# A change to a kernel

A Trainium2 kernel in raw Bass. Each change is traced through the code before it is run; then its result is given, and at the end why.

## The inputs

The reference program's inputs, by name, type and shape:

~~~text
x: float32 [2, 2048, 512]
ctx_512: float32 [2, 154, 256]
L0_xattn_Wq: float32 [512, 512]
L0_xattn_Wkv: float32 [1024, 256]
L0_xattn_Wo: float32 [512, 512]
L0_ffn_W_fc: float32 [2048, 512]
L0_ffn_W_proj: float32 [512, 2048]
L1_xattn_Wq: float32 [512, 512]
L1_xattn_bq: float32 [512]
L1_xattn_Wk: float32 [256, 512]
L1_xattn_bk: float32 [512]
L1_xattn_Wv: float32 [256, 512]
L1_xattn_bv: float32 [512]
L1_ffn_CB: float32 [512, 512]
L1_ffn_SCB: float32 [512]
L1_ffn_bias: float32 [512]
~~~

## The kernel

This version passes the check below. Parts that the changes do not touch are left out, as marked.

~~~python
from contextlib import ExitStack
import concourse.bass as bass
import numpy as np
from concourse import mybir
from concourse.alu_op_type import AluOpType as ALU
ACT = mybir.ActivationFunctionType
AX_X = mybir.AxisListType.X
F32 = mybir.dt.float32
F32R = mybir.dt.float32r
P = 128
D = 512
BATCH, SEQ = 2, 2048
ROWS = BATCH * SEQ
CTX, CTXD = 154, 256
HEADS, HD = 16, 32
FF = 2048
KT = D // P
T = 4
CH = T * P
# ... lines 20 to 27 left out
def spike_thresholds():
    one, beta = np.float32(LIF_THRESHOLD), np.float32(LIF_BETA)
    def count(y):
# ... lines 31 to 46 left out
def neurons(nc, dve, part, y, count, x_rows, lif_step, out_ready, earlier, y_copied=None):
    thresholds = spike_thresholds()
    first = 2 * (part // 3)
    for s in range(2 * (part % 3), 2 * (part % 3) + 2):
        for t in (first, first + 1):
            c, j = count[:, t % 2], t % 2
# ... lines 53 to 59 left out
            elif s < LIF_STEPS:
                dve.wait_ge(lif_step, pair + (2 * s - 1 + j))
                nc.vector.scalar_tensor_tensor(out=c, in0=y[:, t], scalar=thresholds[s], in1=c,
                                               op0=ALU.is_gt, op1=ALU.add).then_inc(lif_step, 1)
            else:
                dve.wait_ge(lif_step, pair + (2 * LIF_STEPS - 1 + j))
                nc.vector.scalar_tensor_tensor(out=x_rows[:, t], in0=c, scalar=1.0 / LIF_STEPS,
                                               in1=x_rows[:, t], op0=ALU.mult, op1=ALU.add).then_inc(out_ready, 1)
# ... lines 68 to 74 stand in the diff
    GC = GH * CTX
    NB = -(-GC // P)
    size = [min(P, GC - b * P) for b in range(NB)]
    PT_RING = NG
    SCALE = HD ** -0.5
    with ExitStack() as ctx:
        def sb(name, shape, dt=F32):
            return ctx.enter_context(nc.sbuf_tensor(name, shape, dt))
        def bank(name, shape):
            return ctx.enter_context(nc.psum_tensor(name, shape, F32))
        def sem(name):
            return ctx.enter_context(nc.semaphore("a_" + name))
        wq_hi, wq_lo = sb("wq_hi", [P, KT, D], F32R), sb("wq_lo", [P, KT, D], F32R)
# ... lines 88 to 94 stand in the diff
        probs = sb("probs_a", [P, 2, T, GC])
        pt_hi, pt_lo = sb("pta_hi", [P, PT_RING, CH], F32R), sb("pta_lo", [P, PT_RING, CH], F32R)
# ... lines 97 to 104 left out
        flat = probs[:].rearrange("p a t c -> p a (t c)")
        ctx_rep = [flat[:, b, 0:KC * GC].rearrange("p (k c) -> p k c", k=KC) for b in range(BATCH)]
        wk_sb, wv_sb = (flat[:, b, KC * GC:KC * (GC + D)].rearrange("p (k n) -> p k n", k=KC) for b in range(2))
        heads_of = [range(b * P // CTX, (b * P + size[b] - 1) // CTX + 1) for b in range(NB)]
# ... lines 109 to 111 left out
        psum_q, psum_o = bank("psum_q", [P, CH]), bank("psum_o_a", [P, CH])
# ... lines 113 to 117 left out
        v_filled, v_hi_done, v_lo_done = sem("v_filled"), sem("v_hi_done"), sem("v_lo_done")
# ... lines 119 to 122 left out
        tr_filled, tr_free = sem("tr_filled"), sem("tr_free")
        wo_filled, wo_free = sem("wo_filled"), sem("wo_free")
        q_filled, q_hi_done, q_lo_done = sem("q_filled"), sem("q_hi_done"), sem("q_lo_done")
        o_hi_done, o_lo_done = sem("o_hi_done"), sem("o_lo_done")
        pt_hi_done, pv_done = sem("pt_hi_done"), sem("pv_done")
# ... lines 128 to 133 stand in the diff
        def after(n, m, par):
            return (n + 1, m + par, 1 - par)
# ... lines 136 to 151 left out
        def is_chunk(n, number):
            return isinstance(n, int) and n == number
# ... lines 154 to 163 left out
        def use_xt(n, t):
            if is_chunk(n, 0):
                return t
            return (n - 1) * TR_USES + (step_start[NG - 1] + 2 * t + 1)
# ... lines 168 to 172 left out
        def v_bank(j):
# ... lines 174 to 180 left out
        def _(sp):
            def load_ln(c, t):
                n, m, par = c
                sp.dma_start(x_ln[:, t], x_view[par, m, t]).then_inc(ln_loaded[t % 2], 16)
            def load_res(c, t):
                n, m, par = c
                if not (isinstance(n, int) and 2 * n + t // 2 == 0):
                    sp.wait_ge(x_stored[t % 2], (n * 2 + t // 2) * 16)
                sp.dma_start(x_res[:, t % 2], x_view[par, m, t]).then_inc(res_loaded[t % 2], 16)
            def load_weights(js):
                for j in js:
                    if j >= 2:
                        sp.wait_ge(w_lo_done, j - 1)
                    src = wq_t[:, j] if j < KT else wo_t[:, j - KT]
                    sp.dma_start(x_res[:, j % 2], src).then_inc(raw_loaded[j % 2], 16)
            for t in range(2):
                load_ln((0, 0, 0), t)
            def load_keys(b, h, loaded):
                sp.dma_start(ctx_rep[b][:, :, h * CTX:(h + 1) * CTX],
                             ctx_t[:, :, b * CTX:(b + 1) * CTX]).then_inc(loaded, 16)
            for b in range(BATCH):
                load_keys(b, 0, ctx_loaded)
            sp.dma_start(wk_sb, wk_t).then_inc(ctx_loaded, 16)
# ... lines 204 to 207 left out
            sp.dma_start(wv_sb, wv_t).then_inc(rep_loaded[0], 16)
# ... lines 209 to 212 left out
            def residual(c):
# ... lines 214 to 216 left out
                for t in range(T):
# ... lines 218 to 221 left out
                    sp.dma_start(o_view[par, m, t], x_res[:, t % 2]).then_inc(x_stored[t % 2], 16)
                    if t + 2 < T:
                        load_res(c, t + 2)
            def body(c, first, last):
                if not last:
                    for t in range(T):
                        sp.wait_ge(tr_filled, use_xt(c[0], t) + 1)
# ... lines 229 to 234 stand in the diff
                else:
                    residual(before(*c))
            chunks(sp, body)
# ... lines 238 to 243 stand in the diff
            pool.wait_ge(consts_set, 1)
            nc.gpsimd.affine_select(out=ident[:], in_=ident[:], compare_op=ALU.not_equal, fill=1.0,
# ... lines 246 to 250 left out
            def inverse_std(n, t):
                q = n * T + t
                wait_apart(pool, mean_var_done, q + 1, spare)
                nc.gpsimd.tensor_scalar(var_eps[:, t:t + 1], mean_var[:, t, 1:2], EPS, None,
                                        ALU.add).then_inc(var_eps_done, 1)
# ... lines 256 to 258 left out
            def zero_v(b):
                for half in (v_hi, v_lo):
                    nc.gpsimd.memset(half[:, b].bitcast(F32), 0.0).then_inc(v_zeroed, 1)
            def weights_lo(lo, hi, js):
                for j in js:
                    pool.wait_ge(w_hi_done, j + 1)
                    nc.gpsimd.tensor_tensor(lo[:, j % KT], x_res[:, j % 2], hi[:, j % KT].bitcast(F32),
                                            ALU.subtract).then_inc(w_lo_done, 1)
# ... lines 267 to 269 left out
            nc.gpsimd.affine_select(out=mask[:], in_=mask[:], compare_op=ALU.is_ge, fill=0.0, base=0,
                                    pattern=[[P, NB], [-CTX, GH]], channel_multiplier=1).then_inc(consts_set, 1)
            pool.wait_ge(consts_set, 5)
            nc.gpsimd.affine_select(out=mask[:], in_=mask[:], compare_op=ALU.is_ge, fill=0.0, base=CTX - 1,
                                    pattern=[[-P, NB], [CTX, GH]], channel_multiplier=-1).then_inc(consts_set, 1)
# ... lines 275 to 291 left out
        def _(act):
            def x_hi(n, t):
                act.wait_ge(tr_filled, use_xt(n, t) + 1)
# ... lines 295 to 297 left out
            def group_hi(filled, count, out, in_, done):
                act.wait_ge(filled, count)
                nc.scalar.copy(out, in_).then_inc(done, 1)
            def weights_hi(hi, js):
                for j in js:
                    act.wait_ge(raw_loaded[j % 2], 16 * (j // 2 + 1))
                    nc.scalar.copy(hi[:, j % KT], x_res[:, j % 2]).then_inc(w_hi_done, 1)
            def values_hi(j):
# ... lines 306 to 308 left out
                for h in heads_of[blk]:
                    cols = slice(h * HD, (h + 1) * HD)
                    nc.scalar.activation(v_hi[rows, b, :, blk, cols], v_source(j)[rows, :, cols], ACT.Copy,
                                         scale=mask[rows, blk, h:h + 1]).then_inc(v_hi_done, 1)
# ... lines 313 to 332 left out
            def p_hi(c, g, b):
# ... lines 334 to 336 left out
                act.wait_ge(tr_filled, use_pt(c[0], g, b) + 1)
                nc.scalar.copy(pt_hi[0:size[b], pt_slot(g, b)], psum_tr[0:size[b], tr_bank(use_pt, c[0], g, b)]).then_inc(pt_hi_done, 1)
            def exps(c, g, t):
                s = c[0] * (NG * T) + (g * T + t)
                act.wait_ge(bias_done, s + 1)
                for h in range(GH):
                    ins = nc.scalar.activation(probs[:, g % 2, t, h * CTX:(h + 1) * CTX],
                                               psum_s[:, t % 2, h // 2, (h % 2) * CTX:(h % 2 + 1) * CTX], ACT.Exp,
                                               bias=bias_max[:, t, h:h + 1], scale=SCALE,
# ... lines 346 to 383 left out
        def _(dve):
            def ln_stats(n, t):
# ... lines 386 to 389 left out
                nc.vector.bn_stats(stats[:, t], x_ln[:, t]).then_inc(stats_done, 1)
                wait_apart(dve, stats_done, q + 1, spare)
                nc.vector.bn_aggr(mean_var[:, t], stats[:, t]).then_inc(mean_var_done, 1)
            def ln_apply(n, t):
                dve.wait_ge(rstd_done, n * T + (t + 1))
                nc.vector.tensor_scalar(x_ln[:, t], x_ln[:, t], mean_var[:, t, 0:1], rstd[:, t:t + 1],
                                        ALU.subtract, ALU.mult).then_inc(xn_ready, 1)
            def x_lo(n, t):
# ... lines 398 to 400 left out
                nc.vector.tensor_tensor(xt_lo[:, :, cols], psum_tr[:, bank].rearrange("p (k c) -> p k c", k=KT),
                                        xt_hi[:, :, cols].bitcast(F32), ALU.subtract).then_inc(tr_free, 1)
            def group_lo(hi_done, G, out, in_, hi, done):
                dve.wait_ge(hi_done, G + 1)
                nc.vector.tensor_tensor(out, in_, hi.bitcast(F32), ALU.subtract).then_inc(done, 1)
# ... lines 406 to 411 left out
            for h in range(GH):
                rows = slice(h * HD, (h + 1) * HD)
                dve.wait_ge(k_hi_done, BATCH * (h + 1))
                for b in range(BATCH):
                    nc.vector.tensor_tensor(k_lo[rows, b, :, h * CTX:(h + 1) * CTX],
                                            psum_s[rows, :, :, b * CTX:(b + 1) * CTX].rearrange("p a c n -> p (a c) n"),
                                            k_hi[rows, b, :, h * CTX:(h + 1) * CTX].bitcast(F32),
                                            ALU.subtract).then_inc(k_lo_done, 1)
# ... lines 420 to 422 left out
            def values_lo(j):
                b, blk = j // NB, j % NB
                rows = slice(0, size[blk])
                dve.wait_ge(v_hi_done, v_pieces(j + 1))
                for h in heads_of[blk]:
                    cols = slice(h * HD, (h + 1) * HD)
                    nc.vector.scalar_tensor_tensor(out=v_lo[rows, b, :, blk, cols], in0=v_source(j)[rows, :, cols],
                                                   scalar=mask[rows, blk, h:h + 1],
                                                   in1=v_hi[rows, b, :, blk, cols].bitcast(F32),
                                                   op0=ALU.mult, op1=ALU.subtract).then_inc(v_lo_done, 1)
# ... lines 433 to 437 left out
            def p_lo(c, g, b):
# ... lines 439 to 441 left out
                nc.vector.tensor_tensor(pt_lo[0:size[b], slot], psum_tr[0:size[b], tr_bank(use_pt, c[0], g, b)],
                                        pt_hi[0:size[b], slot].bitcast(F32), ALU.subtract).then_inc(tr_free, 1)
# ... lines 444 to 514 left out
        def _(pe):
# ... lines 516 to 518 left out
            def x_transposes(n, t):
# ... lines 520 to 524 left out
                mm.then_inc(tr_filled, 1)
# ... lines 526 to 541 left out
            def v_block(j):
# ... lines 543 to 545 left out
                if 2 <= j < NB:
                    pe.wait_ge(v_lo_done, v_pieces(j - 1))
                elif j >= NB + 2:
                    pe.wait_ge(v_lo_done, v_pieces(j - 2))
# ... lines 550 to 557 left out
            pe.wait_ge(v_lo_done, v_pieces(NB - 1))
# ... lines 559 to 561 left out
            pe.wait_ge(k_lo_done, BATCH * GH)
# ... lines 563 to 577 left out
            def p_transposes(c, g, b):
# ... lines 579 to 585 left out
                mm.then_inc(tr_filled, 1)
# ... lines 587 to 599 left out
            def wo_product(c, t, groups=range(NG)):
# ... lines 601 to 617 left out
                if groups[-1] == NG - 1:
                    mm.then_inc(tr_filled if t < 2 else wo_filled, 1)
            def body(c, first, last):
                n = c[0]
                for g in range(NG):
# ... lines 623 to 626 left out
                    for t in range(T):
                        if t + 1 < T:
                            scores(c, g, t + 1)
                        if g == NG - 1 and not first:
                            half = range(NG // 2) if t % 2 == 0 else range(NG // 2, NG)
# ... lines 632 to 647 left out
                    if first and g == 0:
                        v_block(2 * NB - 1)
                        pe.wait_ge(v_lo_done, 2 * PIECES)
                    if g == NG - 1 and not last:
                        if not first:
                            pe.wait_ge(wo_free, n * 2)
                        pe.wait_ge(tr_free, use_xt(after(*c)[0], T - 1) + 1)
# ... lines 655 to 666 left out
            p_transposes(end, 0, NB - 1)
            values(end, 0, NB - 2)
# ... lines 669 to 675 stand in the diff
            return ctx.enter_context(nc.sbuf_tensor(name, shape, dt))
        def sem(name):
            return ctx.enter_context(nc.semaphore("b_" + name))
        wfc_hi = sb("wfc_hi", [P, NF, KT, P], F32R)
        wfc_lo = sb("wfc_lo", [P, NF, KT, P], F32R)
        wpr_hi = sb("wpr_hi", [P, NF, D], F32R)
# ... lines 682 to 688 stand in the diff
        h_lo = sb("h_lo", [P, 2, CH], F32R)
        stats = sb("stats", [P, T, 6])
# ... lines 691 to 697 left out
        psum_fc = ctx.enter_context(nc.psum_tensor("psum_fc", [P, 2, CH], F32))
        psum_y = ctx.enter_context(nc.psum_tensor("psum_y", [P, T, D], F32))
        psum_xt = ctx.enter_context(nc.psum_tensor("psum_xt", [P, 2, KT * P], F32))
# ... lines 701 to 707 stand in the diff
        xn_ready = sem("xn_ready")
        xt_filled = sem("xt_filled")
# ... lines 710 to 717 left out
        x_view = x_in.rearrange("(n t p) d -> n p t d", p=P, t=T)
        o_view = x_out.rearrange("(n t p) d -> n p t d", p=P, t=T)
        W_TILES = 2 * NF
        def w_tile(j):
            f = j // 2
            if j % 2 == 0:
                flat = lambda w: w[:, f, :, :].rearrange("p k n -> p (k n)")
                return w_fc[:, f, :], flat(wfc_hi), flat(wfc_lo)
            return w_proj[:, f, :], wpr_hi[:, f, :], wpr_lo[:, f, :]
# ... lines 727 to 730 left out
                    body(i * 2 + (u - 1), (u + 1) % 2, False, False)
            body(NCH - 1, 1, False, True)
# ... lines 733 to 742 stand in the diff
                sp.dma_start(raw[:, j % T, :], w_tile(j)[0]).then_inc(raw_loaded[j % T], 16)
            def body(n, par, first, last):
                if not first and not last:
                    sp.wait_ge(x_stored, 16 * T * n)
                    sp.dma_start(x_rows[1 - par][:], x_view[n + 1]).then_inc(x_loaded, 16)
                for t in range(0 if last else T):
                    sp.wait_ge(out_ready, T * n + t + 1)
# ... lines 750 to 755 stand in the diff
            pool.wait_ge(ident_ready, 1)
            nc.gpsimd.affine_select(out=ident[:], in_=ident[:], compare_op=ALU.not_equal, fill=1.0,
# ... lines 758 to 763 left out
            def weights_lo(f):
                for j in (2 * f, 2 * f + 1):
                    pool.wait_ge(w_hi_done, j + 1)
                    _, hi, lo = w_tile(j)
                    nc.gpsimd.tensor_tensor(lo, raw[:, j % T, :], hi.bitcast(F32), ALU.subtract).then_inc(w_lo_done, 1)
# ... lines 769 to 771 left out
            def body(n, par, first, last):
                for f in range(NF):
# ... lines 774 to 778 left out
                    nc.gpsimd.tensor_tensor(h_lo[:, f % 2], relu[:, f % 2], h_hi[:, f % 2].bitcast(F32),
                                            ALU.subtract).then_inc(h_lo_done, 1)
            chunks(pool, body)
        @block.scalar
        def _(act):
# ... lines 784 to 787 left out
            def weights_hi(f):
                for j in (2 * f, 2 * f + 1):
                    act.wait_ge(raw_loaded[j % T], 16 * (j // T + 1))
                    nc.scalar.copy(w_tile(j)[1], raw[:, j % T, :]).then_inc(w_hi_done, 1)
# ... lines 792 to 800 left out
            def h_second(n, f):
# ... lines 802 to 804 left out
                nc.scalar.copy(h_hi[:, f % 2], relu[:, f % 2]).then_inc(h_hi_done, 1)
            def copy_y(n):
                act.wait_ge(proj_done, NF * (n + 1))
                for t in range(T):
                    nc.scalar.copy(y[:, t], psum_y[:, t]).then_inc(y_copied, 1)
# ... lines 810 to 824 left out
                    copy_y(n)
            chunks(act, body)
# ... lines 827 to 834 stand in the diff
                done = T * n + T + 6 * n
                dve.wait_ge(stat_step, done)
                nc.vector.tensor_tensor(moments[:, 0], mean_e, mean_o, ALU.add).then_inc(stat_step, 1)
                nc.vector.tensor_tensor(moments[:, 1], mean_e, mean_o, ALU.subtract).then_inc(stat_step, 1)
                nc.vector.tensor_tensor(moments[:, 2], m2_e, m2_o, ALU.add).then_inc(stat_step, 1)
                dve.wait_ge(stat_step, done + 2)
                nc.vector.scalar_tensor_tensor(out=moments[:, 3], in0=moments[:, 1], scalar=D / 4.0,
# ... lines 842 to 844 left out
                nc.vector.tensor_tensor(moments[:, 4], moments[:, 3], moments[:, 2], ALU.add).then_inc(stat_step, 1)
                dve.wait_ge(stat_step, done + 6)
                nc.vector.tensor_scalar(var_eps[:], moments[:, 4], 1.0 / D, EPS, ALU.mult, ALU.add).then_inc(var_ready, 1)
            def ln_apply(n, par, t):
                if t == 0:
                    dve.wait_ge(rstd_done, n + 1)
                if not (isinstance(n, int) and T * n + t < 2):
                    dve.wait_ge(xt_filled, T * n + t - 1)
                nc.vector.tensor_scalar(xn[:, t % 2], x_rows[par][:, t], mean[:, t:t + 1],
                                        rstd[:, t:t + 1], ALU.subtract, ALU.mult).then_inc(xn_ready, 1)
            def x_lo(n, par, t):
                dve.wait_ge(xt_hi_done, T * n + t + 1)
                cols = slice(t * P, (t + 1) * P)
                nc.vector.tensor_tensor(xt_lo[:, par, :, cols],
                                        psum_xt[:, t % 2].rearrange("p (k c) -> p k c", k=KT),
                                        xt_hi[:, par, :, cols].bitcast(F32), ALU.subtract).then_inc(xt_lo_done, 1)
# ... lines 861 to 892 left out
        def _(pe):
# ... lines 894 to 920 left out
            def body(n, par, first, last):
                for f in range(NF):
# ... lines 923 to 930 left out
                        hidden(n + 1, 1 - par, 0)
                    if f == 0 and not first:
# ... lines 933 to 939 stand in the diff
    NT = ROWS // P
    LAST_LAG = 6
    with ExitStack() as ctx:
        def sb(name, shape, dt=F32):
            return ctx.enter_context(nc.sbuf_tensor(name, shape, dt))
        def bank(name, shape):
            return ctx.enter_context(nc.psum_tensor(name, shape, F32))
# ... lines 947 to 956 stand in the diff
        bqk = sb("bqk", [P, BATCH * CTX])
        bqk_hi, bqk_lo = sb("bqk_hi", [P, BATCH * CTX], F32R), sb("bqk_lo", [P, BATCH * CTX], F32R)
        v_rows = sb("v_rows", [HK, 2, D])
        v_hi, v_lo = sb("v_hi", [HK, BATCH, 2, D], F32R), sb("v_lo", [HK, BATCH, 2, D], F32R)
        cb_raw = sb("cb_raw", [P, KT, D])
        cb_hi, cb_lo = sb("cb_hi", [P, KT, D], F32R), sb("cb_lo", [P, KT, D], F32R)
# ... lines 963 to 968 left out
        xn = [sb(f"xn{a}", [P, 2, D]) for a in (1, 2)]
# ... lines 970 to 972 left out
        probs = sb("probs", [P, 2, CTX])
        pt_hi, pt_lo = sb("pt_hi", [HK, 2, 2, P], F32R), sb("pt_lo", [HK, 2, 2, P], F32R)
        scaled = sb("scaled", [P, 2, D])
        psum_xt = [bank(f"psum_xt{a}", [P, KT, P]) for a in (1, 2)]
# ... lines 977 to 984 stand in the diff
        bqk_step, scb_ready = sem("bqk_step"), sem("scb_ready")
        m_hi_done, v_biased = sem("m_hi_done"), sem("v_biased")
        v_hi_done, v_lo_done = sem("v_hi_done"), sem("v_lo_done")
        cb_hi_done, cb_lo_done = sem("cb_hi_done"), sem("cb_lo_done")
        x_loaded, x_stored = sem("x_loaded"), sem("x_stored")
# ... lines 990 to 1002 left out
        x_view = x_in.rearrange("(b i s p) d -> b i p s d", b=BATCH, s=2, p=P)
        o_view = x_out.rearrange("(b i s p) d -> b i p s d", b=BATCH, s=2, p=P)
        slots = x_all[:].rearrange("p (m b) d -> p m b d", b=BATCH)
        def steps(engine, step):
            begin, end = 7, NT - 1
            known = lambda q: isinstance(q, int)
# ... lines 1009 to 1015 left out
        def v_groups(g):
            return {0: (0, 1), 1: (2,), 2: (3,)}.get(g, ()) if isinstance(g, int) else ()
        def free(engine, sem, q, ring):
            if isinstance(q, int):
# ... lines 1020 to 1023 left out
        block = ctx.enter_context(nc.Block())
        @block.sync
        def _(sp):
# ... lines 1027 to 1034 stand in the diff
            sp.dma_start(bv_rows[:], bv.broadcast_to([P, D])).then_inc(v_loaded, 16)
            sp.dma_start(cb_raw[:], cb_t).then_inc(cb_loaded, 16)
            for dst, src in ((bias_rows, bias), (scb_rows, scb)):
                sp.dma_start(dst[:], src.broadcast_to([P, D])).then_inc(rows_loaded, 16)
            for m in range(1, NT // 4):
                sp.wait_ge(x_loaded, 32 * m)
                if m == 2:
                    for t in range(T):
                        sp.wait_ge(last_ready, t + 1)
                        sp.dma_start(x_in[ROWS - CH + t * P:ROWS - CH + (t + 1) * P], last_rows[:, t]
# ... lines 1045 to 1048 left out
            with sp.Fori(0, NT // 4) as m:
                sp.wait_ge(out_ready, m * 4 + 4)
                for b in range(BATCH):
                    sp.dma_start(o_view[b, m], slots[:, bass.ds(m * 2, 2), b]).then_inc(x_stored, 16)
            sp.wait_ge(x_stored, 32 * (NT // 4))
        @block.gpsimd
        def _(pool):
# ... lines 1056 to 1062 left out
            def inverse_std(a, q, par):
                wait_apart(pool, mean_var_done[a], q + 1, spare)
                nc.gpsimd.tensor_scalar(var_eps[a][:, par:par + 1], mean_var[a][:, par, 1:2], EPS, None,
                                        ALU.add).then_inc(var_eps_done[a], 1)
                pool.wait_ge(var_eps_done[a], q + 1)
                nc.gpsimd.tensor_tensor(rstd[a][:, par:par + 1], var_eps[a][:, par:par + 1], minus_half[:],
                                        ALU.pow).then_inc(rstd_done[a], 1)
# ... lines 1070 to 1075 stand in the diff
                                            ALU.subtract).then_inc(cb_lo_done, 1)
                if isinstance(g, int) and g == KT + 1:
                    pool.wait_ge(rows_loaded, 32)
                if has(g - 5):
                    wait_apart(pool, xn_ready[1], g - 4, spare)
                    nc.gpsimd.tensor_tensor(x_all[:, g - 5], x_all[:, g - 5], bias_rows[:], ALU.add).then_inc(biased, 1)
                if has(g - 3):
                    inverse_std(1, g - 3, (r + 1) % 2)
                if has(g - 6):
                    pool.wait_ge(biased, g - 5)
                    wait_apart(pool, scaled_done, g - 5, spare)
                    nc.gpsimd.tensor_tensor(x_all[:, g - 6], scaled[:, r % 2], x_all[:, g - 6], ALU.add).then_inc(out_ready, 1)
            steps(pool, step)
        @block.scalar
# ... lines 1090 to 1096 stand in the diff
            def step(g, r, has):
                if has(g):
                    free(act, s_filled, g, 2)
                    copy_hi(xt_filled[0], g, xt_hi[0][:, r % 2], psum_xt[0][:], xt_hi_done[0])
                for j in v_groups(g):
                    act.wait_ge(v_biased, j + 1)
                    nc.scalar.copy(v_hi[:, j // 2, j % 2], v_rows[:, j % 2]).then_inc(v_hi_done, 1)
                if isinstance(g, int) and 1 <= g <= KT:
                    act.wait_ge(cb_loaded, 16)
                    nc.scalar.copy(cb_hi[:, g - 1], cb_raw[:, g - 1]).then_inc(cb_hi_done, 1)
# ... lines 1107 to 1109 left out
                if has(g - 1):
# ... lines 1111 to 1114 left out
                    nc.scalar.activation(probs[:, par], psum_s[:], ACT.Exp, bias=minus_max[:, par:par + 1],
# ... lines 1116 to 1121 left out
        def _(dve):
            dve.wait_ge(consts_set, 4)
# ... lines 1124 to 1135 stand in the diff
            for e in range(1, KT):
                dve.wait_ge(bqk_step, e)
                nc.vector.scalar_tensor_tensor(out=bqk[:], in0=k_t[:, e], scalar=bq_sb[:, e:e + 1], in1=bqk[:],
                                               op0=ALU.mult, op1=ALU.add).then_inc(bqk_step, 1)
            dve.wait_ge(bqk_step, KT)
            nc.vector.tensor_copy(bqk_hi[:], bqk[:]).then_inc(bqk_step, 1)
            dve.wait_ge(bqk_step, KT + 1)
            nc.vector.tensor_tensor(bqk_lo[:], bqk[:], bqk_hi[:].bitcast(F32), ALU.subtract).then_inc(bqk_step, 1)
# ... lines 1144 to 1150 stand in the diff
                if j == 0:
                    dve.wait_ge(v_loaded, 32)
# ... lines 1153 to 1163 stand in the diff
                                        ALU.subtract).then_inc(xt_lo_done[a], 1)
            def ln_apply(a, q, par):
                dve.wait_ge(rstd_done[a], q + 1)
                free(dve, xt_filled[a], q, 2)
                nc.vector.tensor_scalar(xn[a][:, par], x_all[:, q], mean_var[a][:, par, 0:1],
                                        rstd[a][:, par:par + 1], ALU.subtract, ALU.mult).then_inc(xn_ready[a], 1)
            def step(g, r, has):
                even, odd = r % 2, (r + 1) % 2
                if has(g + 1):
                    free(dve, xn_ready[0], g + 1, 2)
                    if r == 3:
                        wait_apart(dve, x_loaded, (g + 1) * 8 + 32, spare)
                    else:
                        free(dve, stats_done[0], g + 1, 1)
                        dve.sem_inc(spare, 1)
                    nc.vector.bn_stats(stats[0][:, odd], x_all[:, g + 1]).then_inc(stats_done[0], 1)
# ... lines 1180 to 1188 stand in the diff
                    v_group(j)
                if has(g - 1):
# ... lines 1191 to 1194 left out
                if has(g - 2):
                    dve.wait_ge(pt_hi_done, g - 1)
                    nc.vector.tensor_tensor(pt_lo[:, even], psum_pt[:], pt_hi[:, even].bitcast(F32),
                                            ALU.subtract).then_inc(pt_lo_done, 1)
# ... lines 1199 to 1203 left out
                if has(g - 3):
                    dve.wait_ge(inv_done, g - 2)
                    dve.wait_ge(o_filled, g - 2)
                    nc.vector.scalar_tensor_tensor(out=x_all[:, g - 3], in0=psum_o[:], scalar=inv_sum[:, odd:odd + 1],
                                                   in1=x_all[:, g - 3], op0=ALU.mult, op1=ALU.add).then_inc(x_mid, 1)
# ... lines 1209 to 1218 left out
                if isinstance(g, int) and g == 3:
                    dve.wait_ge(rows_loaded, 32)
                    nc.vector.tensor_scalar(scb_rows[:], scb_rows[:], 1.0 / 127.0, None, ALU.mult).then_inc(scb_ready, 1)
                if isinstance(g, int) and g == 6:
                    dve.wait_ge(scb_ready, 1)
                if has(g - 6):
# ... lines 1225 to 1230 stand in the diff
            def prep_group(out, pairs):
# ... lines 1232 to 1257 stand in the diff
                free(pe, xt_lo_done[a], q, 1)
                for k in range(KT):
# ... lines 1260 to 1263 left out
            def step(g, r, has):
# ... lines 1265 to 1267 left out
                for j in v_groups(g):
                    v_group(j)
                if isinstance(g, int) and g == 1:
                    pe.wait_ge(prep_read, 2 * KT)
                    pe.wait_ge(bqk_step, KT + 2)
                if isinstance(g, int) and g in (3, 4):
                    pe.wait_ge(v_lo_done, 2 * (g - 2))
                if isinstance(g, int) and g == 6:
# ... lines 1276 to 1285 left out
                if has(g - 2):
                    pe.wait_ge(exp_done, g - 1)
                    free(pe, pt_lo_done, g - 2, 1)
                    for half in range(2):
                        mm = nc.tensor.transpose(psum_pt[:, half], probs[:, even, half * HK:(half + 1) * HK], ident[:])
                    mm.then_inc(pt_filled, 1)
                if has(g - 3):
                    pe.wait_ge(pt_lo_done, g - 2)
                    free(pe, x_mid, g - 3, 1)
                    for half in range(2):
                        mm = split_matmul(nc, psum_o[:], (pt_hi[:, odd, half], pt_lo[:, odd, half]),
                                          (v_hi[:, odd, half], v_lo[:, odd, half]), half == 0, half == 1)
# ... lines 1298 to 1300 left out
                if has(g - 6):
                    pe.wait_ge(xt_lo_done[1], g - 5)
                    free(pe, scaled_done, g - 6, 1)
                    for k in range(KT):
                        mm = split_matmul(nc, psum_f[:], (xt_hi[1][:, even, k], xt_lo[1][:, even, k]),
                                          (cb_hi[:, k], cb_lo[:, k]), k == 0, k == KT - 1)
                    mm.then_inc(f_filled, 1)
            steps(pe, step)
# ... lines 1309 to 1322 stand in the diff
    from concourse import mybir as _mybir
    from concourse.bass_utils import run_bass_kernel_spmd as _run
    g = {k: _np.asarray(v) for k, v in inputs.items()}
    def tiles(w):
        return w.reshape(-1, 128, w.shape[-1]).transpose(1, 0, 2)
# ... lines 1328 to 1330 left out
    arrays = {
        "x": g["x"].reshape(ROWS, D),
        "ctx_t": tiles(g["ctx_512"].reshape(BATCH * CTX, CTXD).T),
        "wq0_t": tiles(g["L0_xattn_Wq"].T), "wk0_t": tiles(w_kv[:D].T), "wv0_t": tiles(w_kv[D:].T),
        "wo0_t": tiles(g["L0_xattn_Wo"].T),
        "w_fc": g["L0_ffn_W_fc"].T.reshape(KT, P, NF, P).transpose(1, 2, 0, 3).reshape(P, NF, KT * P),
        "w_proj": tiles(g["L0_ffn_W_proj"].T),
        "wq1_t": tiles(g["L1_xattn_Wq"].T), "bq1": column(g["L1_xattn_bq"]),
        "wk1": tiles(g["L1_xattn_Wk"]), "bk1": column(g["L1_xattn_bk"]),
        "wv1": tiles(g["L1_xattn_Wv"]), "bv1": g["L1_xattn_bv"].reshape(1, D),
        "cb_t": tiles(g["L1_ffn_CB"].T),
# ... lines 1342 to 1353 left out
~~~

## The check

Each version is built for the chip and then run in the instruction-level simulator with its race detector on. The run must end, and the outputs must be finite and agree with the reference within bounds. A version can fail by a data race, a semaphore race, a deadlock, NaN or inf, wrong values, a read of memory that it has not written, or a refusal by the build. The simulator fills memory that was never written with NaN and refuses most reads of bytes that still belong to an earlier tile.

## Change 1, to the kernel above

~~~diff
--- before.py
+++ after.py
@@ -68,7 +68,7 @@
 def wait_apart(engine, sem, value, spare):
     engine.wait_ge(sem, value)
     engine.sem_inc(spare, 1)
-def multi_head_attention(nc, x_in, x_out, ctx_t, wq_t, wk_t, wv_t, wo_t):
+def multi_head_attention(nc, x_in, x_out, ctx_t, wq_t, wk_t, wv_t, wo_t, first_rows):
     KC = CTXD // P
     NG = HEADS * HD // P
     GH = P // HD
@@ -88,7 +88,7 @@
         wo_hi, wo_lo = sb("wo_hi", [P, NG, D], F32R), sb("wo_lo", [P, NG, D], F32R)
         k_hi, k_lo = sb("k_hi", [P, BATCH, NG, GC], F32R), sb("k_lo", [P, BATCH, NG, GC], F32R)
         v_hi, v_lo = sb("va_hi", [P, BATCH, NG, NB, P], F32R), sb("va_lo", [P, BATCH, NG, NB, P], F32R)
-        x_ln = sb("x_ln", [P, T, D])
+        x_ln = first_rows
         x_res = sb("x_res", [P, 2, D])
         xt_hi, xt_lo = sb("xta_hi", [P, KT, CH], F32R), sb("xta_lo", [P, KT, CH], F32R)
         q_hi, q_lo = sb("q_hi", [P, 2, CH], F32R), sb("q_lo", [P, 2, CH], F32R)
@@ -128,6 +128,7 @@
         s_filled, max_done, bias_done = sem("s_filled"), sem("max_done"), sem("bias_done")
         exp_done, inv_done, probs_ready = sem("exp_done"), sem("inv_done"), sem("probs_ready")
         res_loaded, x_stored = [sem("res_loaded0"), sem("res_loaded1")], [sem("x_stored0"), sem("x_stored1")]
+        first_loaded = sem("first_loaded")
         spare = sem("spare")
         x_view = x_in.rearrange("(b m t p) d -> b m t p d", b=BATCH, t=T, p=P)
         o_view = x_out.rearrange("(b m t p) d -> b m t p d", b=BATCH, t=T, p=P)
@@ -229,6 +230,10 @@
                         if t >= 2:
                             sp.wait_ge(ln_loaded[t % 2], (after(*c)[0] * 2 + 1) * 16)
                         load_ln(after(*c), t)
+                else:
+                    for t in range(2):
+                        sp.wait_ge(x_stored[t], 16 * T // 2)
+                    sp.dma_start(x_ln[:], o_view[0, 0].rearrange("t p d -> p t d")).then_inc(first_loaded, 16)
                 if first:
                     load_weights(range(KT + 2, 2 * KT))
                     sp.wait_ge(w_lo_done, 2 * KT)
@@ -238,6 +243,7 @@
             residual((NCH - 1, NCH // 2 - 1, 1))
             for parity in range(2):
                 sp.wait_ge(x_stored[parity], 16 * NCH * T // 2)
+            sp.wait_ge(first_loaded, 16)
         @block.gpsimd
         def _(pool):
             nc.gpsimd.memset(ident[:], 0.0).then_inc(consts_set, 1)
@@ -669,7 +675,7 @@
             values(end, 0, NB - 1)
             for t in range(T):
                 wo_product(before(*end), t)
-def spiking_ffn(nc, x_in, x_out, w_fc, w_proj, y, count, last_rows):
+def spiking_ffn(nc, x_in, x_out, w_fc, w_proj, y, count, first_rows, last_rows, next_loads):
     XT_STEP = 11
     with ExitStack() as ctx:
         def sb(name, shape, dt=F32):
@@ -682,7 +688,7 @@
         wpr_lo = sb("wpr_lo", [P, NF, D], F32R)
         xt_hi = sb("xt_hi", [P, 2, KT, CH], F32R)
         xt_lo = sb("xt_lo", [P, 2, KT, CH], F32R)
-        x_rows = [sb("x_rows", [P, T, D]), last_rows]
+        x_rows = [first_rows, last_rows]
         xn = sb("xn", [P, 2, D])
         relu = sb("relu", [P, 2, CH])
         h_hi = sb("h_hi", [P, 2, CH], F32R)
@@ -701,7 +707,7 @@
         ident_ready = sem("ident_ready")
         raw_loaded = [sem(f"raw_loaded{i}") for i in range(4)]
         w_hi_done, w_lo_done = sem("w_hi_done"), sem("w_lo_done")
-        x_loaded, x_stored = sem("x_loaded"), sem("x_stored")
+        x_loaded, x_stored, next_loaded = sem("x_loaded"), sem("x_stored"), sem("next_loaded")
         stat_step = sem("stat_step")
         rstd_done = sem("rstd_done")
         var_ready = sem("var_ready")
@@ -733,10 +739,8 @@
         block = ctx.enter_context(nc.Block())
         @block.sync
         def _(sp):
-            sp.dma_start(x_rows[0][:], x_view[0]).then_inc(x_loaded, 16)
             for j in range(W_TILES):
                 if j == T:
-                    sp.wait_ge(x_loaded, 16)
                     sp.dma_start(x_rows[1][:], x_view[1]).then_inc(x_loaded, 16)
                 if j >= T:
                     sp.wait_ge(w_lo_done, j - T + 1)
@@ -750,6 +754,9 @@
                     sp.dma_start(o_view[n, :, t], x_rows[par][:, t]).then_inc(x_stored, 16)
             chunks(sp, body)
             sp.wait_ge(x_stored, 16 * T * (NCH - 1))
+            for part, source in next_loads:
+                sp.dma_start(part, source).then_inc(next_loaded, 16)
+            sp.wait_ge(next_loaded, 16 * len(next_loads))
         @block.gpsimd
         def _(pool):
             nc.gpsimd.memset(ident[:], 0.0).then_inc(ident_ready, 1)
@@ -827,8 +834,8 @@
         @block.vector
         def _(dve):
             def ln_stats(n, par, t):
-                if t == 0:
-                    dve.wait_ge(x_loaded, 16 * (n + 1))
+                if t == 0 and not (isinstance(n, int) and n == 0):
+                    dve.wait_ge(x_loaded, 16 * n)
                 nc.vector.bn_stats(stats[:, t], x_rows[par][:, t]).then_inc(stat_step, 1)
             def ln_variance(n):
                 mean_e, m2_e, mean_o, m2_o = (stats[:, :, c] for c in (1, 2, 4, 5))
@@ -933,7 +940,7 @@
                         pe.wait_ge(y_copied, T * n)
                     project(n, f)
             chunks(pe, body)
-def single_head_attention_and_linear(nc, x_in, x_out, ctx_t, wq_t, bq, wk, bk, wv, bv, cb_t, scb, bias,
+def single_head_attention_and_linear(nc, x_in, x_out, ctx_sb, wq_t, bq_sb, wk_sb, bk_sb, wv, bv, cb_t, scb, bias,
                                      y, count, last_rows):
     KC = CTXD // P
     HK = CTX // 2
@@ -947,10 +954,8 @@
         def sem(name):
             return ctx.enter_context(nc.semaphore("c_" + name))
         x_all = sb("x_all", [P, NT, D])
-        ctx_sb = sb("ctx_sb", [P, KC, BATCH * CTX])
-        wk_sb, wv_sb = sb("wk_sb", [P, KC, D]), sb("wv_sb", [P, KC, D])
+        wv_sb = sb("wv_sb", [P, KC, D])
         wq_sb = sb("wq_sb", [P, KT, D])
-        bq_sb, bk_sb = sb("bq_sb", [P, KT]), sb("bk_sb", [P, KT])
         bv_rows, bias_rows, scb_rows = sb("bv_rows", [P, D]), sb("bias_rows", [P, D]), sb("scb_rows", [P, D])
         k_t = sb("k_t", [P, KT, BATCH * CTX])
         m_hi, m_lo = sb("m_hi", [P, KT, BATCH * CTX], F32R), sb("m_lo", [P, KT, BATCH * CTX], F32R)
@@ -977,8 +982,10 @@
         psum_s, psum_pt = bank("psum_s", [P, CTX]), bank("psum_pt", [HK, 2, P])
         psum_o, psum_f = bank("psum_o", [P, D]), bank("psum_f", [P, D])
         psum_prep = bank("psum_prep", [P, 2, D])
+        prep_bank = [psum_prep[:, 0], psum_prep[:, 1], psum_f[:], psum_o[:]]
+        v_bank = [prep_bank[j % 3] for j in range(2 * BATCH)]
         lif_step, last_ready, last_stored = sem("lif_step"), sem("last_ready"), sem("last_stored")
-        k_loaded, wq_loaded, v_loaded = sem("k_loaded"), sem("wq_loaded"), sem("v_loaded")
+        wq_loaded, v_loaded = sem("wq_loaded"), sem("v_loaded")
         cb_loaded, rows_loaded = sem("cb_loaded"), sem("rows_loaded")
         consts_set, ones_ready = sem("consts_set"), sem("ones_ready")
         prep_filled, prep_read = sem("prep_filled"), sem("prep_read")
@@ -1027,8 +1034,6 @@
             def load(m):
                 for b in range(BATCH):
                     sp.dma_start(slots[:, 2 * m:2 * m + 2, b], x_view[b, m]).then_inc(x_loaded, 16)
-            for dst, src in ((ctx_sb, ctx_t), (wk_sb, wk), (bk_sb, bk), (bq_sb, bq)):
-                sp.dma_start(dst[:], src).then_inc(k_loaded, 16)
             sp.dma_start(wq_sb[:], wq_t).then_inc(wq_loaded, 16)
             load(0)
             sp.dma_start(wv_sb[:], wv).then_inc(v_loaded, 16)
@@ -1070,6 +1075,10 @@
             def step(g, r, has):
                 if has(g + 1):
                     inverse_std(0, g + 1, (r + 1) % 2)
+                for j in v_groups(g):
+                    pool.wait_ge(v_hi_done, j + 1)
+                    nc.gpsimd.tensor_tensor(v_lo[:, j // 2, j % 2], v_rows[:, j % 2],
+                                            v_hi[:, j // 2, j % 2].bitcast(F32), ALU.subtract).then_inc(v_lo_done, 1)
                 if isinstance(g, int) and 1 <= g <= KT:
                     pool.wait_ge(cb_hi_done, g)
                     nc.gpsimd.tensor_tensor(cb_lo[:, g - 1], cb_raw[:, g - 1], cb_hi[:, g - 1].bitcast(F32),
@@ -1090,7 +1099,7 @@
         def _(act):
             for k in range(KT):
                 act.wait_ge(prep_filled, KT + k + 1)
-                nc.scalar.copy(m_hi[:, k], psum_prep[:, k % 2, 0:BATCH * CTX]).then_inc(m_hi_done, 1)
+                nc.scalar.copy(m_hi[:, k], prep_bank[k][:, 0:BATCH * CTX]).then_inc(m_hi_done, 1)
             def copy_hi(filled, q, out, in_, done):
                 act.wait_ge(filled, q + 1)
                 nc.scalar.copy(out, in_).then_inc(done, 1)
@@ -1124,12 +1133,10 @@
             nc.vector.tensor_copy(ones_r[:], ones[:]).then_inc(ones_ready, 1)
             def last_neurons(part):
                 neurons(nc, dve, part, y, count, last_rows, lif_step, last_ready, 0)
-            for part in range(2):
-                last_neurons(part)
-            dve.wait_ge(k_loaded, 64)
+            last_neurons(0)
             for e in range(KT):
                 dve.wait_ge(prep_filled, e + 1)
-                nc.vector.tensor_scalar(k_t[:, e], psum_prep[:, e % 2, 0:BATCH * CTX], bk_sb[:, e:e + 1], None,
+                nc.vector.tensor_scalar(k_t[:, e], prep_bank[e][:, 0:BATCH * CTX], bk_sb[:, e:e + 1], None,
                                         ALU.add).then_inc(prep_read, 1)
             dve.wait_ge(prep_read, KT)
             nc.vector.tensor_scalar(bqk[:], k_t[:, 0], bq_sb[:, 0:1], None, ALU.mult).then_inc(bqk_step, 1)
@@ -1144,7 +1151,7 @@
             def products_lo():
                 for k in range(KT):
                     dve.wait_ge(m_hi_done, k + 1)
-                    nc.vector.tensor_tensor(m_lo[:, k], psum_prep[:, k % 2, 0:BATCH * CTX], m_hi[:, k].bitcast(F32),
+                    nc.vector.tensor_tensor(m_lo[:, k], prep_bank[k][:, 0:BATCH * CTX], m_hi[:, k].bitcast(F32),
                                             ALU.subtract).then_inc(prep_read, 1)
             def v_group(j):
                 half = j % 2
@@ -1153,11 +1160,8 @@
                 if j >= 2:
                     dve.wait_ge(v_lo_done, j - 1)
                 dve.wait_ge(prep_filled, 2 * KT + j + 1)
-                nc.vector.tensor_tensor(v_rows[:, half], psum_prep[0:HK, half], bv_rows[0:HK], ALU.add
+                nc.vector.tensor_tensor(v_rows[:, half], v_bank[j][0:HK], bv_rows[0:HK], ALU.add
                                         ).then_inc(v_biased, 1)
-                dve.wait_ge(v_hi_done, j + 1)
-                nc.vector.tensor_tensor(v_lo[:, j // 2, half], v_rows[:, half], v_hi[:, j // 2, half].bitcast(F32),
-                                        ALU.subtract).then_inc(v_lo_done, 1)
             def x_lo(a, q, par):
                 dve.wait_ge(xt_hi_done[a], q + 1)
                 nc.vector.tensor_tensor(xt_lo[a][:, par], psum_xt[a][:], xt_hi[a][:, par].bitcast(F32),
@@ -1180,9 +1184,8 @@
                     wait_apart(dve, stats_done[0], g + 2, spare)
                     nc.vector.bn_aggr(mean_var[0][:, odd], stats[0][:, odd]).then_inc(mean_var_done[0], 1)
                 if isinstance(g, int) and g == 0:
+                    last_neurons(1)
                     products_lo()
-                if isinstance(g, int) and 0 <= g < 4:
-                    last_neurons(2 + g)
                 if has(g):
                     x_lo(0, g, even)
                 for j in v_groups(g):
@@ -1225,6 +1228,8 @@
                     free(dve, out_ready, g - 6, 2)
                     dve.wait_ge(f_filled, g - 5)
                     nc.vector.tensor_tensor(scaled[:, even], psum_f[:], scb_rows[:], ALU.mult).then_inc(scaled_done, 1)
+                if isinstance(g, int) and 0 <= g < 4:
+                    last_neurons(2 + g)
             steps(dve, step)
         @block.tensor
         def _(pe):
@@ -1232,26 +1237,21 @@
                 for k, (stat, mov) in enumerate(pairs):
                     mm = nc.tensor.matmul(out, stat, mov, start=(k == 0), stop=(k == len(pairs) - 1))
                 mm.then_inc(prep_filled, 1)
-            pe.wait_ge(k_loaded, 64)
             for e in range(KT):
-                if e >= 2:
-                    pe.wait_ge(prep_read, e - 1)
-                prep_group(psum_prep[:, e % 2, 0:BATCH * CTX],
+                prep_group(prep_bank[e][:, 0:BATCH * CTX],
                            [(wk_sb[:, k, e * P:(e + 1) * P], ctx_sb[:, k]) for k in range(KC)])
             pe.wait_ge(wq_loaded, 16)
             pe.wait_ge(prep_read, KT)
             for d in range(KT):
-                if d >= 2:
-                    pe.wait_ge(prep_read, KT + d - 1)
-                prep_group(psum_prep[:, d % 2, 0:BATCH * CTX],
+                prep_group(prep_bank[d][:, 0:BATCH * CTX],
                            [(wq_sb[:, e, d * P:(d + 1) * P], k_t[:, e]) for e in range(KT)])
             def v_group(j):
                 if j == 0:
                     pe.wait_ge(v_loaded, 32)
                     pe.wait_ge(prep_read, 2 * KT)
-                if j >= 2:
-                    pe.wait_ge(v_biased, j - 1)
-                prep_group(psum_prep[0:HK, j % 2],
+                if j == 3:
+                    pe.wait_ge(v_biased, 1)
+                prep_group(v_bank[j][0:HK],
                            [(ctx_sb[:, k, j * HK:(j + 1) * HK], wv_sb[:, k]) for k in range(KC)])
             def transposes(a, q, par):
                 pe.wait_ge(xn_ready[a], q + 1)
@@ -1309,14 +1309,24 @@
 def cross_attention_ffn_twice(nc, a, out):
     x1 = nc.dram_tensor("x_after_attention", (ROWS, D), F32, kind="Internal").ap()
     x2 = nc.dram_tensor("x_after_spikes", (ROWS, D), F32, kind="Internal").ap()
-    multi_head_attention(nc, a["x"], x1, a["ctx_t"], a["wq0_t"], a["wk0_t"], a["wv0_t"], a["wo0_t"])
     with ExitStack() as ctx:
+        first_rows = ctx.enter_context(nc.sbuf_tensor("first_rows", [P, T, D], F32))
+        multi_head_attention(nc, a["x"], x1, a["ctx_t"], a["wq0_t"], a["wk0_t"], a["wv0_t"], a["wo0_t"], first_rows)
         y = ctx.enter_context(nc.sbuf_tensor("y", [P, T, D], F32))
         count = ctx.enter_context(nc.sbuf_tensor("count", [P, 2, D], F32))
         last_rows = ctx.enter_context(nc.sbuf_tensor("last_rows", [P, T, D], F32))
-        spiking_ffn(nc, x1, x2, a["w_fc"], a["w_proj"], y, count, last_rows)
-        single_head_attention_and_linear(nc, x2, out, a["ctx_t"], a["wq1_t"], a["bq1"], a["wk1"], a["bk1"],
-                                         a["wv1"], a["bv1"], a["cb_t"], a["scb"], a["bias"], y, count, last_rows)
+        flat, used, parts = first_rows[:].rearrange("p t d -> p (t d)"), 0, []
+        for name in ("ctx_t", "wk1", "bk1", "bq1"):
+            shape = a[name].shape
+            width = int(np.prod(shape[1:]))
+            part = flat[:, used:used + width]
+            parts.append(part.rearrange("p (k n) -> p k n", k=shape[1]) if len(shape) == 3 else part)
+            used += width
+        ctx_sb, wk_sb, bk_sb, bq_sb = parts
+        spiking_ffn(nc, x1, x2, a["w_fc"], a["w_proj"], y, count, first_rows, last_rows,
+                    list(zip(parts, (a["ctx_t"], a["wk1"], a["bk1"], a["bq1"]))))
+        single_head_attention_and_linear(nc, x2, out, ctx_sb, a["wq1_t"], bq_sb, wk_sb, bk_sb, a["wv1"], a["bv1"],
+                                         a["cb_t"], a["scb"], a["bias"], y, count, last_rows)
 def kernel(**inputs):
     import numpy as _np
     import concourse.bacc as _bacc
~~~

### Trace

1. The diff in order.
 - Attention takes `first_rows` as `x_ln`. A new semaphore `first_loaded` is added. In the last body SP waits `x_stored[t] >= 32`, then loads `o_view[0, 0]` into `x_ln`; it waits on `first_loaded` at the end.
 - The FFN uses `x_rows = [first_rows, last_rows]`. The chunk 0 load and its `x_loaded` wait go, and DVE waits `16 * n`. SP ends with four `next_loads` into `first_rows`.
 - In the third stage `ctx_sb`, `wk_sb`, `bk_sb`, `bq_sb` become views, and `k_loaded` goes. `prep_bank` has four banks and `v_bank` three. `v_lo` moves from DVE to Pool. The neuron parts are called later.
 - The driver allocates `first_rows` outside the stages and cuts it into parts.

2. Is the carried chunk the right one? Chunk 0 is `(0, 0, 0)`, so its output is `o_view[0, 0]`, rows 0 to 511 in order t, p, d. `rearrange("t p d -> p t d")` gives [128, 4, 512]. The FFN's `x_view[0]` has order p, t, d over the same 512 rows. The contents agree.

3. Do the two waits cover chunk 0's stores? Each parity gets T/2 = 2 stores per chunk, so chunk 0 ends at 32. `load_res` waits `(n * 2 + t // 2) * 16` on the same parity before each reload of the slot, so one parity's stores follow one another and 32 cannot be filled by a later store. The DRAM read is ordered after its writes.

4. Is `x_ln` free when the new load is issued? Chunk 7 is normalised in it and transposed from it by PE. The non-last branch waits `tr_filled >= use_xt(c[0], t) + 1` before reusing a slot; the `else` branch has no such wait, and 32 on `x_stored` dates from chunk 0. Any ordering must come from body 6, where SP finishes `residual` of chunk 5.
 Chunk 7's transposes have index `6 * TR_USES + step_start[NG - 1] + 2 * t + 1`, so they belong to body 6, group NG-1. The output product of chunk 5 for t = 3 is also in that group: `if g == NG - 1 and not first`. SP's residual for t = 3 needs that product. PE matmuls complete in program order, as the Trainium skill states on TensorE, so a product issued after the last transpose would close this.
 The relative place of the t = 3 transpose and the last product, and DVE's order of `x_lo` against the residual add, are in left-out lines. The margin is narrow, but no printed line shows the overlap. This stays open.

5. FFN counts. Chunk 0 needs no wait because its load was awaited by SP in the earlier block. Chunk 1's load makes `x_loaded` 16, and DVE for n = 1 waits 16. In body 1 SP loads chunk 2 for 32, and DVE for n = 2 waits 32. Chunk 7 is loaded in body 6 for 112, and DVE waits 112. The removed SP wait separated two loads on one semaphore; only chunk 1's remains there, so it is not needed.

6. May `next_loads` overwrite `first_rows`? It holds chunks 0, 2, 4, 6. SP first waits `x_stored >= 16 * 4 * 7 = 448`, which is every store through chunk 6. A store follows `out_ready`, the last DVE write of those rows. Chunk 7 is in `last_rows`. All four loads are counted by the wait for 64, so full completion is awaited. Closed.

7. Views. The widths are 2*308 = 616, 2*512 = 1024, 4 and 4, 1648 in all, against 2048 columns. `ctx_t` and `wk1` have three dims and are split by `k`; `bk1` and `bq1` stay [128, 4]. The zip order and the unpack order are both ctx, wk, bk, bq. Parts are disjoint.

8. SBUF. Attention and the FFN only move 8192 bytes. The third stage gains 8192 and drops 2464 + 4096 + 16 + 16 = 6592, a growth of 1600 bytes. The printed large buffers are already near 180 KiB, and further ones are left out, so the total cannot be formed. A refusal is possible but not shown.

9. Four prep banks. Key groups e = 0..3 write prep0, prep1, `psum_f`, `psum_o`, one bank each, with no reuse. Product groups start after `prep_read >= 4`, so all four were read. For k, ACT waits `prep_filled >= 5 + k`, and DVE waits `m_hi_done >= k + 1` before reading that bank, so the two engines never meet on a bank. PE is by then on another bank.

10. V banks. j = 0, 1, 2, 3 use prep0, prep1, `psum_f`, prep0. Group 0 waits `prep_read >= 8`. Group 3 waits `v_biased >= 1`, the read of prep0 by group 0. `psum_f` is first reused at g = 6; at g = 4 PE waits `v_lo_done >= 4`, which follows every `v_biased`. `psum_o` is reused at g = 3, after `prep_read >= 8`. Closed.

11. `v_lo` on Pool. Both inputs are SBUF, so the ban on GpSimd in PSUM is respected. Pool waits `v_hi_done >= j + 1`, after ACT waited `v_biased`. DVE rewrites `v_rows` for j = 2 after `v_lo_done >= 1`, which covers both the ACT and Pool reads.
 Can this cycle? At g = 0 Pool does `inverse_std(0, 1)` first, so DVE's LayerNorm is supplied. It then waits for ACT, which waits for DVE's `v_group`, which waits for PE. At g = 1 DVE's `v_group` needs only Pool's g = 0 work, and Pool again does its `inverse_std` first. No cycle appears.

12. Neurons. Parts run 0, then 1 at g = 0, then 2 to 5 at the ends of g = 0..3, still in order. SP's m = 2 waits for `last_ready` up to 4 before `load(2)`. DVE needs that load for tile 8, at g = 7; for g = 3 the wait is 64, supplied by `load(1)`. Part 5 ends at g = 3, so SP is released in time.

13. Weighing. The riskiest new access is the reload of `x_ln` in attention's last body. If it fails, it fails as a data race with chunk 7's transposes. Its probable closing line is SP's `residual` of chunk 5, through PE order, but that order is partly unseen. Space in the third stage is the second risk. The rest closes by explicit waits, so the forecast leans to a pass with that reservation.

Verdict before the run: it passes the check (chance of passing: 62 in 100).

### Result

The version failed with a data race.

~~~text
RaceCondition: Single-core race (core 0)
WRITE(first_rows) without proper synchronization with prior op READ(first_rows) which is PE instruction #2389, but this WRITE is only synchronized with PE instructions through #2388. The current op is SDMA packets on HWDGE queue of SP (qSPDynamicHW) engines 0,1,2,3,4,5,6,7,8,9,10,11,12,13,14,15 (#98 on engine 0).
Prior Instruction I-4365 :  PE Matmult wait:S[a_tr_free]>=R[PE_tmp_4362] out=[dt.float32@psum_tr_set+512:[[1024, 128], [1, 128]]] in=[dt.float32@ident_a_set:[[128, 128], [1, 128]], dt.float32@first_rows_set+1536:[[2048, 128], [1, 128]]] start_tensor_calc=True stop_tensor_calc=True is_transpose=True tile_size=(128, 128) tile_position=(0, 0) 
Current Instruction I-290 :  SP DMACopy wait:S[a_x_stored1]>=32 out=[dt.float32@first_rows_set:[[2048, 128], [512, 4], [1, 512]]] in=[dt.float32@x_after_attention_set:[[512, 128], [65536, 4], [1, 512]]] queue=qSPDynamicHW mode=Copy oob_is_err=True cce_op=AluOpType.bypass single_packet=False ant_dge_precooked=True  update:S[a_first_loaded]+=16
~~~

## Trying a fix

Step 4 named the missing wait but left the order open. PE #2389 reads `first_rows` from 1536 = 3 * 512, the t = 3 slice; SP's DMACopy follows PE only through #2388. The `else` branch must wait on `tr_filled` for chunk 7's last transposes; `x_stored` concerns other events.

~~~diff
--- before.py
+++ after.py
@@ -234,4 +234,5 @@
                     for t in range(2):
                         sp.wait_ge(x_stored[t], 16 * T // 2)
+                    sp.wait_ge(tr_filled, use_xt(c[0], T - 1) + 1)
                     sp.dma_start(x_ln[:], o_view[0, 0].rearrange("t p d -> p t d")).then_inc(first_loaded, 16)
                 if first:
~~~

The count is the one that the other branch uses for t = 3, and PE raises it after the transposes of that slice; earlier slices precede it in PE order. No cycle is seen: chunk 7's transposes belong to PE's body 6 and need SP only through body 6, including the residual of chunk 5. No space is added. A fault later in the FFN or third stage could still show, since the run stopped in attention. Chance of passing: 86 in 100.

The patched version passed the check.

The run confirms that the wait closes the race and brings no deadlock; the patched version was not run on a chip. The waits that PE makes before chunk 7's transposes stand in left-out lines, so the absence of a cycle, and the order of DVE's own writes of `x_ln` before the reload, rest on this run. The patch cures the fault: SP now reloads `x_ln` only after chunk 7's last transposes. It gives up any overlap of that load with them, and nothing of the change itself. The forecast's reservation about a later fault did not come true, and the printed lines show no further place to mend.

## Why change 1 failed

The deciding rule is in the Trainium skill's architecture overview: engines run in parallel, and unsynchronised access to one memory is a real hazard. Before the change `x_ln` was a private buffer with no load after chunk 7's own, so the last body had nothing to order. A chip is exposed too: if the transposes of the t = 3 slice are late, they can read chunk 0's output in place of chunk 7's normalised rows. Whether timing would show it is not run.

The trace in hindsight. Step 4 reached the right place, then left the question open. Step 13 turned it into "Its probable closing line is SP's `residual` of chunk 5, through PE order", which assumed that this order reaches past the t = 3 transposes. The run shows that it does not.

The printed sibling branch waits `sp.wait_ge(tr_filled, use_xt(c[0], t) + 1)` before each reload of the same slots, and the new path had no counterpart. Step 13 named this access as the riskiest and the fault as a data race, yet the verdict leaned to a pass on an order that no printed line shows.

The space doubt of step 8 did not come true: the patched version was built and passed with the same allocation. The deciding counts of steps 6 and 7 hold.

To carry over. When a change adds a reload of a buffer, for example in a loop's last trip, find the wait that guards the buffer's reload elsewhere and require it, or another order after the last reader, on the new path. A wait on the source of the copy does not by itself protect its destination.
